# Layer 0 incidence mask and degree count: chunks divided between GpSimd and ScalarE

A Trainium2 kernel in raw Bass, reviewed for correctness before it was run.

## The reference

~~~python
import numpy as np
import jax
import jax.numpy as jnp
def _softmax(x, axis=-1):
    return jax.nn.softmax(x, axis=axis)
def _gelu(x):
    return jax.nn.gelu(x, approximate=True)
def _silu(x):
    return jax.nn.silu(x)
def _sigmoid(x):
    return jax.nn.sigmoid(x)
def _layernorm(x, axis=-1, eps=1e-05):
    m = jnp.mean(x, axis=axis, keepdims=True)
    v = jnp.var(x, axis=axis, keepdims=True)
    return (x - m) / jnp.sqrt(v + eps)
def _scatter_add(tgt, idx, src, axis=0):
    return tgt.at[idx].add(src)
def _segment_sum(src, seg, n):
    return jax.ops.segment_sum(src, seg, n)
kernel_name = 'mk_adj_preln_d4_adj_r2_abf3d5'
def setup_inputs(seed: int=0):
    np.random.seed(seed)
    _w = jnp.asarray
    def _rec_inputs():
        import jax
        import jax.numpy as jnp
        _gk = jax.random.key(seed)
        x = -0.0002928 + 1 * jax.random.normal(jax.random.fold_in(_gk, 1), (3327, 256), jnp.float32)
        _w = (1.0 + jnp.arange(3327, dtype=jnp.float32)) ** (-0.5)
        _w = _w / _w.mean()
        _pij = jnp.clip(0.00240457 * _w[:, None] * _w[None, :], 0.0, 1.0)
        _a = jax.random.uniform(jax.random.fold_in(_gk, 2), (3327, 3327)) < _pij
        _a = jnp.logical_or(_a, jnp.swapaxes(_a, -1, -2))
        _a = jnp.logical_or(_a, jnp.eye(3327, dtype=bool))
        _af = _a.astype(jnp.float32)
        _af = _af * jax.random.uniform(jax.random.fold_in(_gk, 3), (3327, 3327), jnp.float32, 0.05, 5.41998)
        adj = _af
        return (x, adj)
    x, adj = _rec_inputs()
    def _L0_gnn_setup():
        import jax, jax.numpy as jnp
        import numpy as np
        N = 4096
        D = 256
        EPS = 1e-12
        key = jax.random.key(seed)
        k1, k2 = jax.random.split(key)
        cur = jax.random.normal(k1, (N, D), dtype=jnp.float32)
        incidence_m = jax.random.normal(k2, (N, N), dtype=jnp.float32)
        return {'cur': cur, 'incidence_m': incidence_m}
    _L0_gnn_all = _L0_gnn_setup()
    _L0_gnn_in = {k: v for k, v in _L0_gnn_all.items() if k in ()}
    del _L0_gnn_all
    def _L1_gnn_setup():
        import jax, jax.numpy as jnp
        import numpy as np
        N = 3072
        D_IN = 256
        D_OUT = 256
        DENSITY = 0.005
        key = jax.random.key(seed)
        ks = jax.random.split(key, 12)
        x = jax.random.normal(ks[0], (N, D_IN), dtype=jnp.float32)
        adj_a = (jax.random.uniform(ks[1], (N, N)) < DENSITY).astype(jnp.float32)
        adj_b = (jax.random.uniform(ks[2], (N, N)) < DENSITY).astype(jnp.float32)
        W_sa = jax.random.normal(ks[3], (D_IN, D_OUT), dtype=jnp.float32) * (1.414 / np.sqrt(D_IN + D_OUT))
        a_sa = jax.random.normal(ks[4], (1, 2 * D_OUT), dtype=jnp.float32) * (1.414 / np.sqrt(1 + 2 * D_OUT))
        stdv = 1.0 / np.sqrt(D_OUT)
        W_gcnb = jax.random.uniform(ks[5], (D_IN, D_OUT), minval=-stdv, maxval=stdv, dtype=jnp.float32)
        b_gcnb = jax.random.uniform(ks[6], (D_OUT,), minval=-stdv, maxval=stdv, dtype=jnp.float32)
        s = 1.0 / np.sqrt(2 * D_IN)
        Wa = jax.random.uniform(ks[7], (1, 2 * D_IN), minval=-s, maxval=s, dtype=jnp.float32)
        ba = jax.random.uniform(ks[8], (1,), minval=-s, maxval=s, dtype=jnp.float32)
        Wb = jax.random.uniform(ks[9], (1, 2 * D_IN), minval=-s, maxval=s, dtype=jnp.float32)
        bb = jax.random.uniform(ks[10], (1,), minval=-s, maxval=s, dtype=jnp.float32)
        return {'x': x, 'adj_a': adj_a, 'adj_b': adj_b, 'W_sa': W_sa, 'a_sa': a_sa, 'W_gcnb': W_gcnb, 'b_gcnb': b_gcnb, 'Wa': Wa, 'ba': ba, 'Wb': Wb, 'bb': bb}
    _L1_gnn_all = _L1_gnn_setup()
    _L1_gnn_in = {k: v for k, v in _L1_gnn_all.items() if k in ('W_sa', 'a_sa', 'W_gcnb', 'b_gcnb', 'Wa', 'ba', 'Wb', 'bb')}
    del _L1_gnn_all
    def _L2_gnn_setup():
        import jax, jax.numpy as jnp
        import numpy as np
        N = 4096
        D = 256
        key = jax.random.key(seed)
        ks = jax.random.split(key, 6)
        s = 1.0 / np.sqrt(D)
        return {'x': jax.random.normal(ks[0], (N, D), jnp.float32), 'spatial_encoding': jax.random.normal(ks[1], (N, N), jnp.float32), 'edge_encoding': jax.random.normal(ks[2], (N, N), jnp.float32), 'Wq': jax.random.normal(ks[3], (D, D), jnp.float32) * s, 'bq': jnp.zeros((D,), jnp.float32), 'Wk': jax.random.normal(ks[4], (D, D), jnp.float32) * s, 'bk': jnp.zeros((D,), jnp.float32), 'Wv': jax.random.normal(ks[5], (D, D), jnp.float32) * s, 'bv': jnp.zeros((D,), jnp.float32)}
    _L2_gnn_all = _L2_gnn_setup()
    _L2_gnn_in = {k: v for k, v in _L2_gnn_all.items() if k in ('Wq', 'bq', 'Wk', 'bk', 'Wv', 'bv')}
    del _L2_gnn_all
    def _L3_gnn_setup():
        import jax, jax.numpy as jnp
        import numpy as np
        N = 4096
        D = 256
        L = 2
        NEG_SLOPE = 0.01
        def _gat_layer(x, W, adj):
            proj = x @ W
            Wh, Ws = jnp.split(proj, 2, axis=-1)
            scores = Wh @ Ws.T
            a = jax.nn.softmax(scores, axis=-1) * adj
            out = a @ Wh
            out = out + x
            return jax.nn.leaky_relu(out, NEG_SLOPE)
        key = jax.random.key(seed)
        k1, k2, k3 = jax.random.split(key, 3)
        inputs = jax.random.normal(k1, (N, D), dtype=jnp.float32)
        adj = jax.random.randint(k2, (N, N), 0, 2).astype(jnp.float32)
        W_stack = jax.random.normal(k3, (L, D, 2 * D), dtype=jnp.float32) * (1.0 / np.sqrt(D))
        return {'inputs': inputs, 'adj': adj, 'W_stack': W_stack}
    _L3_gnn_all = _L3_gnn_setup()
    _L3_gnn_in = {k: v for k, v in _L3_gnn_all.items() if k in ('W_stack',)}
    del _L3_gnn_all
    return {'x': x, 'adj': adj, 'L1_gnn_W_sa': _L1_gnn_in['W_sa'], 'L1_gnn_a_sa': _L1_gnn_in['a_sa'], 'L1_gnn_W_gcnb': _L1_gnn_in['W_gcnb'], 'L1_gnn_b_gcnb': _L1_gnn_in['b_gcnb'], 'L1_gnn_Wa': _L1_gnn_in['Wa'], 'L1_gnn_ba': _L1_gnn_in['ba'], 'L1_gnn_Wb': _L1_gnn_in['Wb'], 'L1_gnn_bb': _L1_gnn_in['bb'], 'L2_gnn_Wq': _L2_gnn_in['Wq'], 'L2_gnn_bq': _L2_gnn_in['bq'], 'L2_gnn_Wk': _L2_gnn_in['Wk'], 'L2_gnn_bk': _L2_gnn_in['bk'], 'L2_gnn_Wv': _L2_gnn_in['Wv'], 'L2_gnn_bv': _L2_gnn_in['bv'], 'L3_gnn_W_stack': _L3_gnn_in['W_stack']}
def reference(x, adj, L1_gnn_W_sa, L1_gnn_a_sa, L1_gnn_W_gcnb, L1_gnn_b_gcnb, L1_gnn_Wa, L1_gnn_ba, L1_gnn_Wb, L1_gnn_bb, L2_gnn_Wq, L2_gnn_bq, L2_gnn_Wk, L2_gnn_bk, L2_gnn_Wv, L2_gnn_bv, L3_gnn_W_stack):
    import jax
    import jax.numpy as jnp
    def _L0_gnn_ref(cur, incidence_m):
        import jax, jax.numpy as jnp
        import numpy as np
        N = 4096
        D = 256
        EPS = 1e-12
        mask = incidence_m > 0
        head = jax.lax.stop_gradient(mask.astype(incidence_m.dtype))
        head = head / jnp.maximum(jnp.sqrt(jnp.sum(head * head, axis=-1, keepdims=True)), EPS)
        inc = incidence_m + head
        edge_fea = inc @ cur
        edge_degree = jnp.sum(inc, axis=-1, keepdims=True)
        return edge_fea / edge_degree
    def _L1_gnn_ref(x, adj_a, adj_b, W_sa, a_sa, W_gcnb, b_gcnb, Wa, ba, Wb, bb):
        import jax, jax.numpy as jnp
        import numpy as np
        N = 3072
        D_IN = 256
        D_OUT = 256
        DENSITY = 0.005
        type_sum_a = adj_a @ x
        type_sum_b = adj_b @ x
        attn_a = jax.nn.sigmoid(jnp.concatenate([type_sum_a, x], axis=1) @ Wa.T + ba)
        attn_b = jax.nn.sigmoid(jnp.concatenate([type_sum_b, x], axis=1) @ Wb.T + bb)
        h = x @ W_sa
        Hd = h.shape[1]
        s_left = h @ a_sa[0, :Hd]
        s_right = h @ a_sa[0, Hd:]
        scores = s_left[:, None] + s_right[None, :]
        e = jnp.where(adj_a != 0, jnp.exp(-jax.nn.leaky_relu(scores, 0.01)), 0.0)
        attn = e / (jnp.sum(e, axis=1, keepdims=True) + 1e-05)
        x_a = attn @ h
        x_b = adj_b @ (x @ W_gcnb) + b_gcnb
        return jax.nn.sigmoid(attn_a * x_a + attn_b * x_b)
    def _L2_gnn_ref(x, spatial_encoding, edge_encoding, Wq, bq, Wk, bk, Wv, bv):
        import jax, jax.numpy as jnp
        import numpy as np
        N = 4096
        D = 256
        q = x @ Wq.T + bq
        k = x @ Wk.T + bk
        v = x @ Wv.T + bv
        scale = 1.0 / jnp.sqrt(jnp.asarray(q.shape[-1], q.dtype))
        a = q @ k.T * scale + spatial_encoding + edge_encoding
        attn = jax.nn.softmax(a, axis=-1)
        return attn @ v
    def _L3_gnn_ref(inputs, adj, W_stack):
        import jax, jax.numpy as jnp
        import numpy as np
        N = 4096
        D = 256
        L = 2
        NEG_SLOPE = 0.01
        def _gat_layer(x, W, adj):
            proj = x @ W
            Wh, Ws = jnp.split(proj, 2, axis=-1)
            scores = Wh @ Ws.T
            a = jax.nn.softmax(scores, axis=-1) * adj
            out = a @ Wh
            out = out + x
            return jax.nn.leaky_relu(out, NEG_SLOPE)
        x = inputs
        for l in range(W_stack.shape[0]):
            x = _gat_layer(x, W_stack[l], adj)
        return x
    h = jnp.maximum(_layernorm(x, axis=-1), 0.0)
    x = x + _L0_gnn_ref(h, adj)
    h = jnp.maximum(_layernorm(x, axis=-1), 0.0)
    x = x + _L1_gnn_ref(h, adj, adj, L1_gnn_W_sa, L1_gnn_a_sa, L1_gnn_W_gcnb, L1_gnn_b_gcnb, L1_gnn_Wa, L1_gnn_ba, L1_gnn_Wb, L1_gnn_bb)
    h = jnp.maximum(_layernorm(x, axis=-1), 0.0)
    x = x + _L2_gnn_ref(h, adj, adj, L2_gnn_Wq, L2_gnn_bq, L2_gnn_Wk, L2_gnn_bk, L2_gnn_Wv, L2_gnn_bv)
    h = jnp.maximum(_layernorm(x, axis=-1), 0.0)
    x = x + _L3_gnn_ref(h, adj, L3_gnn_W_stack)
    return x
_drawn_inputs = setup_inputs
def setup_inputs(seed=0):
    import zlib
    import numpy as np
    out = dict(_drawn_inputs(seed))
    spreads = {'L2_gnn_bq': (0.0, 0.781), 'L2_gnn_bk': (0.0, 2.0), 'L2_gnn_bv': (0.0, 0.1)}
    factors = {'L1_gnn_W_sa': 4.031, 'L1_gnn_a_sa': 8.0, 'L1_gnn_b_gcnb': 43.302}
    for name, (base, spread) in spreads.items():
        noise = np.random.default_rng([zlib.crc32(name.encode()), seed]).standard_normal(out[name].shape)
        drawn = base * np.exp(spread * noise) if base else spread * noise
        out[name] = jnp.asarray(drawn.astype(out[name].dtype))
    for name, factor in factors.items():
        out[name] = (out[name] * factor).astype(out[name].dtype)
    return out
~~~

## The kernel before

This version passed the check below.

Parts that the change does not touch are left out, as marked.

~~~python
from contextlib import ExitStack
import concourse.bass as bass
from concourse import mybir
P = 128
D = 256
DC = D // P
N = 3327
NB = -(-N // P)
NP = NB * P
CW = 512
NCH = -(-NP // CW)
GSTEPS = 2 * NCH
LN_EPS = 1e-5
SIGMOID_FROM = -87.0
LOW = -3.0e38
F32 = mybir.dt.float32
F32R = mybir.dt.float32r
ALU = mybir.AluOpType
ACT = mybir.ActivationFunctionType
AX = mybir.AxisListType
SCORES_AT = [(0, 1), (2, 3), (4,), (5,), (6,), (), ()]
COUNTS_AT = [(0, 1), (2, 3), (4, 5), (6,), (), (), ()]
assert [c for cs in SCORES_AT for c in cs] == list(range(NCH))
def width(c):
    return min(CW, NP - c * CW)
def live(c):
    return min(CW, N - c * CW)
def cols(c, w):
    return slice(c * CW, c * CW + w)
def wait_past(engine, semaphore, value):
    if isinstance(value, int) and value <= 0:
        return
    engine.wait_ge(semaphore, value)
def blocks(engine, slot):
    pairs = NB // 2
    for k in range(2):
        slot(0, k)
    with engine.Fori(1, pairs - 1) as half:
        for k in range(2):
            slot(half, k)
    for k in range(2):
        slot(pairs - 1, k)
def following(half, k):
    return (half, 1) if k == 0 else (half + 1, 0)
def previous(half, k):
    return (half, 0) if k == 1 else (half - 1, 1)
def chunk_after(half, k, c, steps=NCH, by=1):
    if c + by < steps:
        return half, k, c + by
    return None if is_last(half, k) else (*following(half, k), c + by - steps)
def lanes(period, ring):
    lane = [p % ring for p in range(period)]
    if lane[-1] == lane[0]:
        lane[-1] = (lane[-1] + 1) % ring
    ago = [next(a for a in range(1, period + 1) if lane[(p - a) % period] == lane[p]) for p in range(period)]
    assert min(ago) >= 2
    return lane, ago
AHEAD = 2
TURNS = {(NCH, 2): lanes(2 * NCH, 2), (NCH, 3): lanes(2 * NCH, 3), (GSTEPS, 3): lanes(2 * GSTEPS, 3)}
def stream(half, k, c, steps=NCH, ring=2):
    lane, ago = TURNS[steps, ring]
    return steps * (2 * half + k) + c, lane[steps * k + c], ago[steps * k + c]
def is_last(half, k):
    return isinstance(half, int) and 2 * half + k == NB - 1
def graph_layers(nc, x, adj, eye, w_sa, a_sa, w_gcnb, b_gcnb, gate_w, gate_b, w_q, w_k, w_v, b_q, b_k,
                 b_v, w_stack, out):
    with ExitStack() as ctx:
        def sb(name, shape, dt=F32):
            return ctx.enter_context(nc.sbuf_tensor(name, shape, dt))
        def sem(name):
            return ctx.enter_context(nc.semaphore(name))
        def sems(name):
            return [sem(f"{name}{k}") for k in range(2)]
        ps = ctx.enter_context(nc.psum_tensor("ps", [P, 8, CW], F32))
        score_ps = [ps[:, k, :] for k in range(2)]
# ... lines 76 to 79 left out
        def turned_h_ps(n):
            return ps[:, 6 if n < 2 else 7, 0:D]
        prep_a_ps = [ps[:, 6, 0:D], ps[:, 0, 0:D]]
        prep_b_ps = [ps[:, 7, :], ps[:, 1, :]]
        values = sb("values", [P, NB, 2, D], F32R)
        keys = sb("keys", [P, DC, 2, NP], F32R)
        values2 = keys[:].rearrange("p a b n -> p (a b n)").rearrange("p (j s d) -> p j s d", s=2, d=D)
        row_in = [sb(f"row_in{k}", [P, NP]) for k in range(2)]
        row = [sb(f"row{k}", [P, NP]) for k in range(2)]
        s_right = sb("s_right", [P, NP])
        s_left = sb("s_left", [P, NB, 2])
# ... lines 91 to 102 left out
        side2 = [sb(f"side2{k}", [P, D]) for k in range(2)]
        new_x = [sb(f"new_x{k}", [P, D]) for k in range(2)]
        new_h = [sb(f"new_h{k}", [P, D]) for k in range(2)]
        new_ht = [sb(f"new_ht{k}", [P, DC, P]) for k in range(2)]
        stat = [sb(f"stat{k}", [P, 40]) for k in range(2)]
        part = [sb(f"part{k}", [P, 2, NCH]) for k in range(2)]
        spare = [sb(f"spare{k}", [P, NCH + 1]) for k in range(2)]
        norm_parts = sb("norm_parts", [P, NB, 6])
        norm = sb("norm", [P, NB, 4])
        minus_half = sb("minus_half", [P, NB // 2])
        plus_half = sb("plus_half", [P, 1])
        bias_row = sb("bias_row", [P, D])
        bias_col = sb("bias_col", [P, 2, DC])
        gate_cols = sb("gate_cols", [P, 2, 4])
        gate_bias = sb("gate_bias", [P, 2])
        fold = [sb(f"fold{k}", [P, DC, P]) for k in range(2)]
        sa_cols = weights[:, :, 0:D + 1]
        mix_cols = weights[:, :, D + 1:2 * D + 3]
        right_cols = weights[:, :, 2 * D + 3:2 * D + 3 + P]
        def dram(name, shape):
            return nc.dram_tensor(name, shape, F32, kind="Internal").ap()
        x_mid = [dram(f"x_mid{n}", (NB, P, D)) for n in range(4)]
        h_mid = [dram(f"h_mid{n}", (NB, P, D)) for n in range(3)]
        ht_mid = [dram(f"ht_mid{n}", (NB, P, DC, P)) for n in range(4)]
        adj_rows = adj.rearrange("(b p) n -> b p n", p=P)
        def st(k, a, w=1):
            return stat[k][:, a:a + w]
        consts_in = sem("consts_in")
        consts_set = sem("consts_set")
        out_stored = sems("out_stored")
        shared = {name: sem(name) for name in (
            "prep_hi", "prep_lo",
            "side_done", "sums_read")}
        shared.update({name: sems(name) for name in ("adj_in", "base_in", "ht_in")})
        frame = ["ready", "turned", "hi_done", "lo_done", "multiplied",
                 "chain2"]
        normed = ["var", "rstd"]
        features = ["h_done", "h_turned", "h_out"]
        attention = ["wts_in", "prep_mm", "query_mm", "query_hi", "query_lo",
                     "score_mm", "score_out", "top", "exp_done", "chain"]
        own_pairs = [["stored"], ["stored"], ["stored"], ["stored"], ["extra_in"]]
        own = [
            normed + features + ["prep_var", "prep_rstd", "prep_h", "prep_chain", "raw_done", "count_done",
                                 "inverse", "root", "chain"],
            normed + features + ["wts_in", "wts_set", "prep_mm", "prep_chain", "raw_done", "arg_done",
                                 "exp_done", "left_here", "ts_done", "ts_turned", "ts_out", "mix_mm", "gate_arg",
                                 "gate_exp", "sig_arg", "sig_tanh"],
            normed + features + attention + ["prep_fold", "query_fold"],
            features + attention,
            ["h_out"] + attention,
        ]
        phases = []
        for n in range(5):
            named = {name: sem(f"{name}_{n}") for name in frame + own[n]}
            named.update({name: sems(f"{name}_{n}_") for name in ["prep_in"] + own_pairs[n]})
            phases.append({**shared, **named, "layer": n, "block0": NB * n, "half0": NB // 2 * n,
                           "half1": NB // 2 * (n - 1)})
        block = ctx.enter_context(nc.Block())
        end = (NB // 2 - 1, 1)
        def alone(engine):
            engine.wait_ge(consts_in, 16)
        @block.sync
        def _(sp):
            sp.dma_start(ident[:], eye).then_inc(consts_in, 16)
            def at(array, b):
                if isinstance(b, int):
                    return array[b]
                view = array[bass.ds(b, 1)]
                names = " ".join("cde"[:len(array.shape) - 2])
                return view.rearrange(f"o p {names} -> (o p) {names}")
            def prep_loads(n, ht_from, h_from=None):
                s = phases[n]
                for k in range(2):
                    sp.dma_start(row_in[k][:], adj_rows[k]).then_inc(s["adj_in"][k], 16)
                def slot(half, k):
                    b = 2 * half + k
                    wait_past(sp, s["prep_mm"], b - 1)
                    sp.dma_start(ht_in[k][:], at(ht_from, b)).then_inc(s["prep_in"][k], 16)
                    if h_from is not None:
                        sp.dma_start(values[:, bass.ds(b, 1), 1, :].rearrange("p o d -> p (o d)").bitcast(F32),
                                     at(h_from, b)).then_inc(s["prep_in"][k], 16)
                blocks(sp, slot)
            def layer_loads(n, base_from, ht_from, stores, adj_freed, adj_per, extra_from=None):
                s = phases[n]
                def load_adj(half, k):
                    sp.wait_ge(adj_freed(s), adj_per * (2 * half + k - 1))
                    sp.dma_start(row_in[k][:], at(adj_rows, 2 * half + k)).then_inc(s["adj_in"][k], 16)
                def load_ht(half, k):
                    if n in (2, 3, 4):
# ... lines 192 to 195 left out
                def store(half, k):
                    b = 2 * half + k
                    sp.wait_ge(s["h_out"], b + 1)
                    if n == 4:
                        sp.dma_start(at(out, b), new_x[k][:]).then_inc(out_stored[k], 16)
                        return
                    for tile, array in stores:
                        sp.dma_start(at(array, b), tile[k][:]).then_inc(s["stored"][k], 16)
                sp.wait_ge(s["prep_lo"], NB + s["block0"])
                for k in range(2):
                    if ht_from is not None:
                        load_ht(0, k)
                def slot(half, k):
# ... lines 209 to 217 left out
                    if isinstance(half, int) and b == 0:
                        return
                    prev = (half, 0) if k == 1 else (half - 1, 1)
                    store(*prev)
# ... lines 222 to 226 left out
            for k in range(2):
                for part_of in range(2):
                    sp.dma_start(row[k][:, part_of * 7 * D:(7 + part_of * 6) * D].rearrange("p (b d) -> p b d", d=D),
                                 x[k * NB // 2 + part_of * 7:k * NB // 2 + 7 + part_of * 6].rearrange("b p d -> p b d"))\
                      .then_inc(phases[0]["prep_in"][k], 16)
            for k in range(2):
                sp.dma_start(row_in[k][:], adj_rows[k]).then_inc(phases[0]["adj_in"][k], 16)
            layer_loads(0, x, None, [(new_x, x_mid[0]), (new_h, h_mid[0]), (new_ht, ht_mid[0])],
                        lambda s: s["ready"], NCH)
# ... lines 236 to 245 left out
            layer_loads(1, x_mid[0], ht_mid[0], [(new_x, x_mid[1]), (new_ht, ht_mid[1])],
                        lambda s: s["turned"], GSTEPS)
            s = phases[2]
            for i, w in enumerate((w_q, w_k, w_v)):
# ... lines 250 to 269 left out
        def _(pe):
            pe.wait_ge(consts_in, 16)
            def turn(s, src, g, c, source_ready):
                value, j, ago = g
                wait_past(pe, s["lo_done"], value - ago + 1)
                source_ready()
                for i in range(width(c) // P):
                    mm = pe.transpose(turn_ps[j][:, i * P:(i + 1) * P], src[:, c * CW + i * P:c * CW + (i + 1) * P],
                                      ident[:])
                mm.then_inc(s["turned"], 1)
            def multiply(s, bank, vals, g, c):
                value, j, _ = g
                pe.wait_ge(s["lo_done"], value + 1)
                for i in range(width(c) // P):
                    jb = c * (CW // P) + i
                    pe.matmul(bank, turned_hi[j][:, i * P:(i + 1) * P],
# ... lines 286 to 298 left out
            def turn_row(s, half, k, c, ring=2):
                turn(s, row[k], stream(half, k, c, ring=ring), c,
                     lambda: pe.wait_ge(s["ready"], NCH * (2 * half + k) + c + 1))
            def layer0(half, k):
# ... lines 303 to 329 left out
            def turn_step(half, k, g):
                if g < NCH:
                    turn(s, row_in[k], stream(half, k, g, GSTEPS, 3), g,
                         lambda: pe.wait_ge(s["adj_in"][k], 16 * (half + 1 + s["half0"])))
                else:
                    turn(s, row[k], stream(half, k, g, GSTEPS, 3), g - NCH,
                         lambda: pe.wait_ge(s["ready"], NCH * (2 * half + k) + g - NCH + 1))
            def layer1(half, k):
# ... lines 338 to 375 left out
            for n in (2, 3, 4):
# ... lines 377 to 404 left out
                def scores(half, k, c):
# ... lines 406 to 408 left out
                    wait_past(pe, s["score_out"], NCH * b + c - 1)
                    w = width(c)
                    for i in range(DC):
                        for q, side_of_key in ((query_hi, 0), (query_hi, 1), (query_lo, 0)):
                            mm = pe.matmul(score_ps[j][:, 0:w], q[k][:, i, :], keys[:, i, side_of_key, cols(c, w)],
                                           start=(i == 0 and q is query_hi and side_of_key == 0),
                                           stop=(i == DC - 1 and q is query_lo))
# ... lines 416 to 426 left out
                            for a in SCORES_AT[c]:
                                scores(*following(half, k), a)
                        if after := chunk_after(half, k, c):
                            turn_row(s, *after)
                        multiply(s, sum_ps[k], values, stream(half, k, c), c)
                        if c == 4 and not (isinstance(half, int) and b == 0) and n < 4:
                            turn_h(s, *previous(half, k))
                        if c == 5 and not (isinstance(half, int) and half == NB // 2 - 1):
                            query(half + 1, k)
                blocks(pe, attend)
                if n < 4:
                    turn_h(s, NB // 2 - 1, 1)
        @block.scalar
        def _(act):
            def hi_part(s, g, c):
                value, j, ago = g
                act.wait_ge(s["turned"], value + 1)
                wait_past(act, s["multiplied"], value - ago + 1)
                act.activation(turned_hi[j][:, 0:width(c)], turn_ps[j][:, 0:width(c)], ACT.Copy)\
                   .then_inc(s["hi_done"], 1)
            def side_copy(s, half, k):
                b = 2 * half + k
                steps = GSTEPS if s["layer"] == 1 else NCH
                act.wait_ge(s["multiplied"], steps * (b + 1))
                wait_past(act, s["sums_read"], b - 1 + s["block0"])
                if s["layer"] == 1:
                    act.activation(new_h[k][:], score_ps[k][:, D:2 * D], ACT.Copy)
                act.activation(side[k][:], sum_ps[k][:, D:2 * D], ACT.Copy).then_inc(s["side_done"], 1)
            def ht_copy(s, half, k):
                b = 2 * half + k
                act.wait_ge(s["h_turned"], b + 1)
                stores = {0: 3, 1: 2, 2: 3, 3: 2}[s["layer"]]
                wait_past(act, s["stored"][k], 16 * stores * half)
                act.activation(new_ht[k][:].rearrange("p c n -> p (c n)"), turned_h_ps(s["layer"]), ACT.Copy)\
                   .then_inc(s["h_out"], 1)
            s = phases[0]
            half_nb = NB // 2
            for k in range(2):
                act.wait_ge(s["prep_h"], k + 1)
                act.activation(values[:, k * half_nb:(k + 1) * half_nb, 0, :],
                               row[k][:].rearrange("p (b d) -> p b d", d=D), ACT.Relu).then_inc(s["prep_hi"], half_nb)
            def count(half, k, c):
                act.wait_ge(s["raw_done"], NCH * (2 * half + k) + c + 1)
                act.activation(row[k][:, cols(c, width(c))], row[k][:, cols(c, width(c))], ACT.Copy,
                               accum_out=part[k][:, 0, c:c + 1]).then_inc(s["count_done"], 1)
            for c in range(NCH):
                count(0, 0, c)
            def layer0(half, k):
                b = 2 * half + k
                for c in range(NCH):
                    if after := chunk_after(half, k, c, by=AHEAD):
                        hi_part(s, stream(*after, ring=3), after[2])
                    if not is_last(half, k):
                        for a in COUNTS_AT[c]:
                            count(*following(half, k), a)
                    if not (isinstance(half, int) and b == 0):
                        if c == 0:
                            side_copy(s, *previous(half, k))
                        if c == 5:
                            ht_copy(s, *previous(half, k))
            for c in range(AHEAD):
                hi_part(s, stream(0, 0, c, ring=3), c)
            blocks(act, layer0)
            side_copy(s, NB // 2 - 1, 1)
            ht_copy(s, NB // 2 - 1, 1)
            s = phases[1]
            def prep1(half, k):
                b = 2 * half + k
                act.wait_ge(s["prep_in"][k], 32 * (half + 1))
                alone(act)
                act.activation(values[:, bass.ds(b, 1), 0, :].rearrange("p o d -> p (o d)"),
                               values[:, bass.ds(b, 1), 1, :].rearrange("p o d -> p (o d)").bitcast(F32), ACT.Copy)
                act.wait_ge(s["prep_mm"], b + 1)
                alone(act)
                act.activation(s_right[:, bass.ds(b * P, P)], prep_a_ps[k][:, 0:P], ACT.Copy)
                act.activation(values2[:, bass.ds(b, 1), 0, :].rearrange("p o d -> p (o d)"),
                               prep_b_ps[k][:, 0:D], ACT.Copy).then_inc(s["prep_hi"], 1)
            blocks(act, prep1)
            act.wait_ge(s["prep_lo"], NB + s["block0"])
            def positive_part(half, k, c):
                b = 2 * half + k
                if c == 0:
                    act.wait_ge(s["left_here"], b + 1)
                wait_past(act, s["turned"], GSTEPS * (b - 2) + NCH + c + 1)
                act.activation(row[k][:, cols(c, width(c))], s_right[:, cols(c, width(c))], ACT.Relu,
                               bias=st(k, 26), scale=99.0).then_inc(s["raw_done"], 1)
            def exponential(half, k, c):
                b = 2 * half + k
                act.wait_ge(s["arg_done"], NCH * b + c + 1)
                act.activation(row[k][:, cols(c, width(c))], row[k][:, cols(c, width(c))], ACT.Exp,
                               bias=st(k, 27), scale=-0.01).then_inc(s["exp_done"], 1)
            for c in range(NCH):
# ... lines 519 to 521 left out
            def ts_copy(half, k):
                act.wait_ge(s["ts_turned"], 2 * half + k + 1)
                act.activation(fold[k][:].rearrange("p c n -> p (c n)"), small_ps, ACT.Copy).then_inc(s["ts_out"], 1)
            def gate_exp(half, k):
                act.wait_ge(s["gate_arg"], 2 * half + k + 1)
# ... lines 527 to 560 left out
            for n in (2, 3, 4):
                s = phases[n]
                def prep(half, k):
# ... lines 564 to 572 left out
                    alone(act)
                    act.activation(keys[:, :, 0, bass.ds(b * P, P)], key_src, ACT.Copy)
                    act.activation(values[:, bass.ds(b, 1), 0, :].rearrange("p o d -> p (o d)"), value_src,
                                   ACT.Copy).then_inc(s["prep_hi"], 1)
                blocks(act, prep)
                def query_hi_part(half, k):
                    b = 2 * half + k
                    wait_past(act, s["score_mm"], NCH * (b - 1))
                    if n == 2:
                        act.wait_ge(s["query_fold"], b + 1)
                        act.activation(query_hi[k], fold[k][:], ACT.Copy, scale=1.0 / 32)\
                           .then_inc(s["query_hi"], 1)
                    else:
                        act.wait_ge(s["query_mm"], b + 1)
                        act.activation(query_hi[k], small_ps.rearrange("p (c n) -> p c n", c=DC), ACT.Copy)\
                           .then_inc(s["query_hi"], 1)
                query_hi_part(0, 0)
                query_hi_part(0, 1)
                def exponential(half, k, c):
                    b = 2 * half + k
                    if c == 0:
                        act.wait_ge(s["top"], b + 1)
                    act.activation(row[k][:, cols(c, live(c))], row[k][:, cols(c, live(c))], ACT.Exp,
                                   bias=st(k, 1), accum_out=part[k][:, 1, c:c + 1])\
                       .then_inc(s["ready"] if n == 2 else s["exp_done"], 1)
                def attend(half, k):
# ... lines 599 to 621 left out
        def _(dve):
# ... lines 623 to 631 left out
            def lo_part(s, g, c):
# ... lines 633 to 635 left out
                dve.tensor_tensor(turned_lo[j][:, 0:width(c)], turn_ps[j][:, 0:width(c)],
                                  turned_hi[j][:, 0:width(c)].bitcast(F32), ALU.subtract).then_inc(s["lo_done"], 1)
            def take_wait(k, column):
                dve.memset(spare[k][:, column:column + 1], 0.0)
# ... lines 640 to 651 left out
            for k in range(2):
# ... lines 653 to 659 left out
                of_k = slice(k * half_nb, (k + 1) * half_nb)
                dve.tensor_scalar(norm[:, of_k, 2], norm[:, of_k, 1], LN_EPS, None, ALU.add).then_inc(s["prep_var"], 1)
            for k in range(2):
                dve.wait_ge(s["prep_rstd"], k + 1)
                for j in range(half_nb):
                    b = k * half_nb + j
                    last = dve.tensor_scalar(row[k][:, j * D:(j + 1) * D], row[k][:, j * D:(j + 1) * D],
                                             norm[:, b, 0:1], norm[:, b, 3:4], ALU.subtract, ALU.mult)
                last.then_inc(s["prep_h"], 1)
            for k in range(2):
                dve.wait_ge(s["prep_hi"], (k + 1) * half_nb)
# ... lines 671 to 674 left out
            def degree_count(half, k):
                b = 2 * half + k
                dve.wait_ge(s["count_done"], NCH * (b + 1))
                dve.tensor_reduce(st(k, 14), part[k][:, 0, :], AX.X, ALU.add).then_inc(s["inverse"], 1)
            def inverse_norm(half, k):
                b = 2 * half + k
# ... lines 681 to 684 left out
            def incidence(half, k, c):
                w = width(c)
                dve.scalar_tensor_tensor(out=row[k][:, cols(c, w)], in0=row[k][:, cols(c, w)], scalar=st(k, 16),
                                         in1=row_in[k][:, cols(c, w)], op0=ALU.mult, op1=ALU.add,
                                         accum_out=part[k][:, 1, c:c + 1]).then_inc(s["ready"], 1)
            def epilogue0(half, k):
                b = 2 * half + k
# ... lines 692 to 694 left out
                dve.wait_ge(s["side_done"], b + 1 + s["block0"])
                dve.wait_ge(s["base_in"][k], 16 * (half + 1 + s["half0"]))
                wait_stores(s, 3, half, k)
                dve.tensor_tensor(new_x[k][:], sum_ps[k][:, 0:D], side[k][:], ALU.add).then_inc(s["sums_read"], 1)
# ... lines 699 to 760 left out
            def masked(half, k, c):
                b = 2 * half + k
                w = width(c)
                dve.wait_ge(s["adj_in"][k], 16 * (half + 1 + s["half0"]))
                dve.wait_ge(s["exp_done"], NCH * b + c + 1)
                dve.scalar_tensor_tensor(out=row[k][:, cols(c, w)], in0=row_in[k][:, cols(c, w)], scalar=0.0,
                                         in1=row[k][:, cols(c, w)], op0=ALU.not_equal, op1=ALU.mult,
                                         accum_out=part[k][:, 0, c:c + 1]).then_inc(s["ready"], 1)
            def left(half, k):
                dve.tensor_scalar(st(k, 26, 2), s_left[:, bass.ds(2 * half + k, 1), :]
# ... lines 771 to 805 left out
            def result1(half, k):
                b = 2 * half + k
                link = chained(s["chain2"], PER1 * b + 9)
                dve.wait_ge(s["sig_tanh"], b + 1)
                dve.wait_ge(s["base_in"][k], 16 * (half + 1 + s["half0"]))
                link(dve.tensor_scalar(new_x[k][:], side[k][:], 0.5, 0.5, ALU.mult, ALU.add))
                link(dve.tensor_tensor(new_x[k][:], new_x[k][:], base[k][:], ALU.add))
# ... lines 813 to 842 left out
            for n in (2, 3, 4):
                s = phases[n]
                if n == 2:
                    dve.wait_ge(s["wts_in"], 6 * 16)
                    for k in range(2):
                        dve.memset(row[k][:, N:NP], 0.0)
                def prep(half, k):
                    b = 2 * half + k
# ... lines 851 to 885 left out
                def score_out(half, k, c):
# ... lines 887 to 889 left out
                    dve.wait_ge(s["score_mm"], NCH * b + c + 1)
                    wait_past(dve, s["turned"], NCH * (b - 2) + c + 1)
                    top = part[k][:, 0, c:c + 1]
                    if n == 2:
                        dve.wait_ge(s["adj_in"][k], 16 * (half + 1 + s["half0"]))
                        take_wait(k, c)
                        dve.tensor_tensor_reduce(row[k][:, cols(c, w)], score_ps[j][:, 0:w],
                                                 row_in[k][:, cols(c, w)], 2.0, LOW, ALU.add, ALU.max, top)\
                           .then_inc(s["score_out"], 1)
                    else:
                        dve.tensor_scalar(row[k][:, cols(c, w)], score_ps[j][:, 0:w], 1.0, LOW, ALU.mult,
                                          ALU.max, accum_out=top).then_inc(s["score_out"], 1)
                def row_top(half, k):
                    b = 2 * half + k
                    dve.wait_ge(s["score_out"], NCH * (b + 1))
                    link = chained(s["chain"], b)
                    link(dve.tensor_reduce(st(k, 0), part[k][:, 0, :], AX.X, ALU.max))
                    dve.tensor_scalar(st(k, 1), st(k, 0), -1.0, None, ALU.mult).then_inc(s["top"], 1)
                def weigh(half, k, c):
                    b = 2 * half + k
                    w = live(c)
                    if n == 2:
                        return
                    dve.wait_ge(s["exp_done"], NCH * b + c + 1)
                    dve.wait_ge(s["adj_in"][k], 16 * (half + 1 + s["half0"]))
                    dve.tensor_tensor(row[k][:, cols(c, w)], row[k][:, cols(c, w)], row_in[k][:, cols(c, w)],
                                      ALU.mult).then_inc(s["ready"], 1)
                for k in range(2):
# ... lines 918 to 926 left out
                def epilogue(half, k):
                    b = 2 * half + k
                    link = chained(s["chain2"], {2: 6, 3: 3, 4: 4}[n] * b)
                    link(dve.tensor_reduce(st(k, 17), part[k][:, 1, :], AX.X, ALU.add))
                    link(dve.reciprocal(st(k, 18), st(k, 17)))
                    dve.wait_ge(s["side_done"], b + 1 + s["block0"])
                    dve.wait_ge(s["base_in"][k], 16 * (half + 1 + s["half0"]))
                    if n < 4:
                        wait_stores(s, {2: 3, 3: 2}[n], half, k)
# ... lines 936 to 942 left out
                    if n == 2:
                        variance(link, new_x[k][:], k, s["var"])
                        return
                    leaky = dve.scalar_tensor_tensor(out=new_x[k][:], in0=new_x[k][:], scalar=0.01,
                                                     in1=new_x[k][:], op0=ALU.mult, op1=ALU.max)
                    if n == 3:
                        leaky.then_inc(s["h_done"], 1)
                        return
                    link(leaky)
                    dve.wait_ge(s["extra_in"][k], 16 * (half + 1))
# ... lines 953 to 957 left out
                            for a in SCORES_AT[c]:
                                score_out(*following(half, k), a)
                            if NCH - 1 in SCORES_AT[c]:
                                row_top(*following(half, k))
                        if c + 2 < NCH:
                            weigh(half, k, c + 2)
                        elif not is_last(half, k):
                            weigh(*following(half, k), c + 2 - NCH)
                        if after := chunk_after(half, k, c):
                            lo_part(s, stream(*after), after[2])
                        if not (isinstance(half, int) and b == 0):
                            if c == 1:
                                epilogue(*previous(half, k))
                            if c == 3 and n == 2:
                                epilogue_h(s, *previous(half, k), 6)
                        if c == 5 and not (isinstance(half, int) and half == NB // 2 - 1):
                            if n == 2:
                                query_fold_part(half + 1, k)
                            query_lo_part(half + 1, k)
                blocks(dve, attend)
                epilogue(*end)
                if n == 2:
                    epilogue_h(s, *end, 6)
        @block.gpsimd
        def _(pool):
            pool.wait_ge(consts_set, 2)
            def rstd(arg, done):
                def slot(half, k):
                    pool.wait_ge(arg, 2 * half + k + 1)
                    nc.gpsimd.tensor_tensor(st(k, 13), st(k, 12), minus_half[:, 0:1], ALU.pow).then_inc(done, 1)
                return slot
            s = phases[0]
            for k in range(2):
                of_k = slice(k * NB // 2, (k + 1) * NB // 2)
                pool.wait_ge(s["prep_var"], k + 1)
                nc.gpsimd.tensor_tensor(norm[:, of_k, 3], norm[:, of_k, 2], minus_half[:], ALU.pow)\
                  .then_inc(s["prep_rstd"], 1)
            def mask(half, k):
                b = 2 * half + k
                pool.wait_ge(s["adj_in"][k], 16 * (half + 1 + s["half0"]))
                wait_past(pool, s["turned"], NCH * (b - 1))
                nc.gpsimd.tensor_tensor(spare[k][:, 0:1], minus_half[:, 0:1], minus_half[:, 0:1], ALU.add)
                for c in range(NCH):
                    nc.gpsimd.tensor_scalar(row[k][:, cols(c, width(c))], row_in[k][:, cols(c, width(c))], 0.0, None,
                                            ALU.is_gt).then_inc(s["raw_done"], 1)
            def root(half, k):
                pool.wait_ge(s["inverse"], 2 * half + k + 1)
                nc.gpsimd.tensor_tensor(st(k, 15), st(k, 14), plus_half[:], ALU.pow).then_inc(s["root"], 1)
            norm0 = rstd(s["var"], s["rstd"])
            def layer0(half, k):
                if not is_last(half, k):
                    mask(*following(half, k))
                if not (isinstance(half, int) and 2 * half + k == 0):
                    norm0(*previous(half, k))
                if not is_last(half, k):
                    root(*following(half, k))
            pool.wait_ge(s["prep_lo"], NB)
            mask(0, 0)
            root(0, 0)
            blocks(pool, layer0)
            norm0(*end)
            s = phases[1]
            norm1 = rstd(s["var"], s["rstd"])
            def add_right(half, k):
                b = 2 * half + k
                for c in range(NCH):
                    pool.wait_ge(s["raw_done"], NCH * b + c + 1)
                    nc.gpsimd.tensor_tensor(row[k][:, cols(c, width(c))], row[k][:, cols(c, width(c))],
                                            s_right[:, cols(c, width(c))], ALU.add).then_inc(s["arg_done"], 1)
            def layer1(half, k):
                if not is_last(half, k):
                    add_right(*following(half, k))
                if not (isinstance(half, int) and 2 * half + k == 0):
                    norm1(*previous(half, k))
            add_right(0, 0)
            blocks(pool, layer1)
            norm1(*end)
            s = phases[2]
            blocks(pool, rstd(s["var"], s["rstd"]))
def kernel(x, adj, L1_gnn_W_sa, L1_gnn_a_sa, L1_gnn_W_gcnb, L1_gnn_b_gcnb, L1_gnn_Wa, L1_gnn_ba, L1_gnn_Wb,
           L1_gnn_bb, L2_gnn_Wq, L2_gnn_bq, L2_gnn_Wk, L2_gnn_bk, L2_gnn_Wv, L2_gnn_bv, L3_gnn_W_stack):
    import numpy as np
    import concourse.bacc as bacc
    from concourse.bass_utils import run_bass_kernel_spmd
    nc = bacc.Bacc("TRN2", target_bir_lowering=False, num_devices=1)
    def plain(a):
        return np.ascontiguousarray(np.asarray(a))
    x, adj = plain(x), plain(adj)
    x_pad = np.zeros((NP, D), x.dtype)
# ... lines 1047 to 1051 left out
    def on_all(a):
        return plain(np.tile(plain(a).reshape(1, -1), (P, 1)))
    def by_feature(a):
        return plain(plain(a).reshape(-1, P).T)
    arrays = {
        "in_x": x_pad.reshape(NB, P, D),
# ... lines 1058 to 1073 left out
    args = [nc.dram_tensor(name, a.shape, mybir.dt.from_np(a.dtype), kind="ExternalInput").ap()
            for name, a in arrays.items()]
    out = nc.dram_tensor("out", (NB, P, D), F32, kind="ExternalOutput").ap()
    graph_layers(nc, *args, out)
    result = run_bass_kernel_spmd(nc, [arrays], core_ids=[0])
    return result.results[0]["out"].reshape(NP, D)[:N]
~~~

## The change

Layer 0 turns each adjacency row block into a 0/1 mask and counts its ones before the incidence row is formed. GpSimd used to build all seven mask chunks and ScalarE only counted them. The change leaves chunks 0 to 3 on GpSimd and lets ScalarE build chunks 4 to 6 itself, with a Relu of the adjacency followed by a Sign whose accumulator output gives the count. The counting order in `COUNTS_AT` is rearranged so that ScalarE works on its own chunks while GpSimd prepares the others.

~~~diff
--- before.py
+++ after.py
@@ -18,9 +18,10 @@
 ALU = mybir.AluOpType
 ACT = mybir.ActivationFunctionType
 AX = mybir.AxisListType
 SCORES_AT = [(0, 1), (2, 3), (4,), (5,), (6,), (), ()]
-COUNTS_AT = [(0, 1), (2, 3), (4, 5), (6,), (), (), ()]
+MASKS_POOL = 4
+COUNTS_AT = [(4,), (5, 0), (6, 1), (2, 3), (), (), ()]
 assert [c for cs in SCORES_AT for c in cs] == list(range(NCH))
 def width(c):
     return min(CW, NP - c * CW)
 def live(c):
@@ -141,9 +142,9 @@
         attention = ["wts_in", "prep_mm", "query_mm", "query_hi", "query_lo",
                      "score_mm", "score_out", "top", "exp_done", "chain"]
         own_pairs = [["stored"], ["stored"], ["stored"], ["stored"], ["extra_in"]]
         own = [
-            normed + features + ["prep_var", "prep_rstd", "prep_h", "prep_chain", "raw_done", "count_done",
+            normed + features + ["prep_var", "prep_rstd", "prep_h", "prep_chain", "raw_done", "relu_done", "count_done",
                                  "inverse", "root", "chain"],
             normed + features + ["wts_in", "wts_set", "prep_mm", "prep_chain", "raw_done", "arg_done",
                                  "exp_done", "left_here", "ts_done", "ts_turned", "ts_out", "mix_mm", "gate_arg",
                                  "gate_exp", "sig_arg", "sig_tanh"],
@@ -465,13 +466,23 @@
                 act.wait_ge(s["prep_h"], k + 1)
                 act.activation(values[:, k * half_nb:(k + 1) * half_nb, 0, :],
                                row[k][:].rearrange("p (b d) -> p b d", d=D), ACT.Relu).then_inc(s["prep_hi"], half_nb)
             def count(half, k, c):
-                act.wait_ge(s["raw_done"], NCH * (2 * half + k) + c + 1)
-                act.activation(row[k][:, cols(c, width(c))], row[k][:, cols(c, width(c))], ACT.Copy,
-                               accum_out=part[k][:, 0, c:c + 1]).then_inc(s["count_done"], 1)
-            for c in range(NCH):
-                count(0, 0, c)
+                b = 2 * half + k
+                tile = row[k][:, cols(c, width(c))]
+                if c < MASKS_POOL:
+                    act.wait_ge(s["raw_done"], MASKS_POOL * b + c + 1)
+                    act.activation(tile, tile, ACT.Copy, accum_out=part[k][:, 0, c:c + 1])\
+                       .then_inc(s["count_done"], 1)
+                    return
+                act.wait_ge(s["adj_in"][k], 16 * (half + 1 + s["half0"]))
+                wait_past(act, s["turned"], NCH * (b - 1))
+                act.activation(tile, row_in[k][:, cols(c, width(c))], ACT.Relu).then_inc(s["relu_done"], 1)
+                act.wait_ge(s["relu_done"], (NCH - MASKS_POOL) * b + c - MASKS_POOL + 1)
+                act.activation(tile, tile, ACT.Sign, accum_out=part[k][:, 0, c:c + 1])\
+                   .then_inc(s["count_done"], 1)
+            for a in [c for cs in COUNTS_AT for c in cs]:
+                count(0, 0, a)
             def layer0(half, k):
                 b = 2 * half + k
                 for c in range(NCH):
                     if after := chunk_after(half, k, c, by=AHEAD):
@@ -996,9 +1007,9 @@
                 b = 2 * half + k
                 pool.wait_ge(s["adj_in"][k], 16 * (half + 1 + s["half0"]))
                 wait_past(pool, s["turned"], NCH * (b - 1))
                 nc.gpsimd.tensor_tensor(spare[k][:, 0:1], minus_half[:, 0:1], minus_half[:, 0:1], ALU.add)
-                for c in range(NCH):
+                for c in range(MASKS_POOL):
                     nc.gpsimd.tensor_scalar(row[k][:, cols(c, width(c))], row_in[k][:, cols(c, width(c))], 0.0, None,
                                             ALU.is_gt).then_inc(s["raw_done"], 1)
             def root(half, k):
                 pool.wait_ge(s["inverse"], 2 * half + k + 1)
~~~

## The check

The check is the build for the chip, then a run in the instruction-level simulator with its race detector on. The run must end, and the outputs must be finite and agree with the reference within bounds. The ways it can end:

A. it passes
B. a data race: two accesses to the same memory (SBUF, PSUM or DRAM) that nothing orders, a PSUM bank conflict among them
C. a semaphore race: a wait that different increments can meet, or an increment or clear that is not ordered with a wait and can change what the wait sees
D. deadlock or hang: instructions wait on each other for ever, whether the build finds the cycle, the simulator stops, or the run times out
E. NaN or inf turns up in an output or on the way
F. wrong values: finite, but they differ from the reference by more than the check allows
G. a read of memory that was never written or still holds another tile's data, or an access out of bounds
H. the build refuses the kernel: no space, an operand or instruction that the hardware rules do not allow, or a check of the builder such as low-precision accumulation
I. the chip stops the program with an error

## The review, before the run

Sizes: N=3327, NB=26, NP=3328, NCH=7. Chunk 6 is 256 wide. The flattened `COUNTS_AT` order is 4, 5, 0, 6, 1, 2, 3, so every chunk appears once per block.

**Row buffer at the start of layer 0 (least trust).** Before block 0, `row[0]` and `row[1]` do not hold masks. They hold the normalised x, 13 blocks of 256 columns each, which fills all 3328 columns. ScalarE reads them into the high half of `values` and raises `prep_hi`. VectorE then does `dve.wait_ge(s["prep_hi"], (k + 1) * half_nb)` and makes the low half. Its body is not shown, but the unrounded features exist only in `row[k]`, so it must read `row[k]` before raising `prep_lo`.

The old code protected that read indirectly. GpSimd does `pool.wait_ge(s["prep_lo"], NB)` before `mask(0, 0)`, and every ScalarE count waited on `raw_done` from that mask. ScalarE itself has no `prep_lo` wait in layer 0.

Now the first call is `count(0, 0, 4)`:
- It takes the new branch and waits for `adj_in[0]` >= 16. That is a DMA issued at the start of the kernel and independent of `prep_lo`.
- `wait_past(act, s["turned"], NCH * (b - 1))` has value -7 and returns without a wait.
- The Relu then writes `row[0]` columns 2048 to 2559. `count(0, 0, 5)` does the same for 2560 to 3071.
- Only the third call, chunk 0, waits on `raw_done` and so inherits `prep_lo`. Chunk 6 follows it and is covered.

ScalarE's earlier `prep_h` waits order only VectorE's normalisation, not its later low-part read. Nothing therefore orders VectorE's read of `row[0]` with the Relu writes of chunks 4 and 5.

The overlap is also plausible in time. VectorE starts the k=0 low part about when ScalarE runs the k=1 high part. Both are about 3328 elements per partition, and the Trainium skill's overview gives VectorE 0.96 GHz against ScalarE's 1.2 GHz. ScalarE can reach chunk 4 while VectorE is still reading. An overwritten value would also spoil the low half of `values`, but the race comes first.

**Row buffer in steady state.** For block b, ScalarE waits `turned` >= 7(b-1), so PE has read block b-2. The earlier `hi_part` waits are already at least that far. Safe.

**row_in reuse.** The load of b+2 waits for `ready` of block b. That follows `incidence`, which follows `count_done`, which follows the Relu. Safe.

**part[k] column 0.** Block b writes it after `turned` of b-2, which is behind that block's `degree_count`. Safe.

**Relu to Sign on one engine.** `relu_done` is waited at 3b + c - 3, which is 3b+1, 3b+2 and 3b+3 for chunks 4, 5 and 6. Calls come in that order, and the total is 78. Safe.

**raw_done.** There are four increments per block, and waits run to 4b + c + 1 for c of 0 to 3. They match. `count_done` still rises seven per block, so `degree_count` is unchanged.

**Deadlock.** ScalarE at slot b needs `adj_in` of b+1, which needs `ready` of b-1. That was reached long before, and GpSimd's mask has the same need. No cycle found.

**Semaphores.** The visible lists come to about 141 with the new one, under the 256 on the core, of which some are reserved.

**Numerics.** Relu leaves the non-negative adjacency as it is, and Sign gives 1 or 0. Padded columns must be zero, as `is_gt` already needed for the count. The result is the same mask.

**Build.** These are ordinary fp32 SBUF activations with the same accumulator output as before. The only small doubt is whether the Sign member is accepted.

Chances: A 6%, B 85%, C 2%, D 1%, E 1%, F 3%, G 1%, H 1%, I 0%.

Forecast: B

## The result

The version failed with a data race.

~~~text
RaceCondition: Single-core race (core 0)
WRITE(row0) without proper synchronization with prior op READ(row0) which is Activation instruction #1, but this WRITE is only synchronized with Activation instructions through #0.
Prior Instruction I-6300 : ACT Activation out=[dt.float32r@values_set:[[13312, 128], [512, 13], [1, 256]]] in=[dt.float32@row0_set:[[3328, 128], [1, 3328]], 0, 1, 0] func=ActivationFunctionType.Relu  update:S[prep_hi]+=13
Current Instruction I-6304 : ACT Activation wait:S[adj_in0]>=16 out=[dt.float32@row0_set+2048:[[3328, 128], [1, 512]]] in=[dt.float32@row_in0_set+2048:[[3328, 128], [1, 512]], 0, 1, 0] func=ActivationFunctionType.Relu  update:S[relu_done_0]++1
~~~

## The repair

A later version passed the same check. Against the failing version:

~~~diff
--- before.py
+++ after.py
@@ -474,18 +474,19 @@
                     act.activation(tile, tile, ACT.Copy, accum_out=part[k][:, 0, c:c + 1])\
                        .then_inc(s["count_done"], 1)
                     return
                 act.wait_ge(s["adj_in"][k], 16 * (half + 1 + s["half0"]))
                 wait_past(act, s["turned"], NCH * (b - 1))
                 act.activation(tile, row_in[k][:, cols(c, width(c))], ACT.Relu).then_inc(s["relu_done"], 1)
                 act.wait_ge(s["relu_done"], (NCH - MASKS_POOL) * b + c - MASKS_POOL + 1)
                 act.activation(tile, tile, ACT.Sign, accum_out=part[k][:, 0, c:c + 1])\
                    .then_inc(s["count_done"], 1)
+            act.wait_ge(s["prep_lo"], NB)
             for a in [c for cs in COUNTS_AT for c in cs]:
                 count(0, 0, a)
             def layer0(half, k):
                 b = 2 * half + k
                 for c in range(NCH):
                     if after := chunk_after(half, k, c, by=AHEAD):
                         hi_part(s, stream(*after, ring=3), after[2])
                     if not is_last(half, k):
                         for a in COUNTS_AT[c]:
~~~

## Why

The fault is the new branch of `count` as the first calls of layer 0 use it. ScalarE writes into `row[0]` without waiting for the earlier users of that buffer.

Before block 0, `row[k]` holds normalised features. ScalarE's first Activation copies them through Relu into `values` for k=0 and raises `prep_hi` by 13. This is the printed prior instruction I-6300, which reads all 3328 columns of `row0`. It is also the first activation that ScalarE's code issues, so the tool's "#1" fits it, and "through #0" reads as no earlier ScalarE activation being covered.

The flattened `COUNTS_AT` starts with 4, so `count(0, 0, 4)` comes first.
- Its branch waits for `s["adj_in"][k]` at `16 * (half + 1 + s["half0"])`, which is 16 here.
- The `turned` wait has the value 7 × (0 − 1) = −7, and `wait_past` returns without waiting.
- The Relu then writes `row0` from column 4 × 512 = 2048, 512 wide. I-6304 shows exactly this: wait `adj_in0` ≥ 16, output at offset 2048, update `relu_done_0`.

The adjacency DMA has nothing to do with `prep_hi`. No chain leads from the completion of I-6300 to the start of I-6304. Both are on ScalarE, and the detector did not take program order on that engine as ordering.

The earlier version had such a chain. ScalarE's read raised `prep_hi`, VectorE waited for it, and GpSimd ran `pool.wait_ge(s["prep_lo"], NB)` before `mask(0, 0)`. That mask raised `raw_done`, on which every count waited. Moving chunks 4 to 6 off GpSimd cut this chain for chunk 4, and also for chunk 5, which is second in the order. Chunk 0 comes third and waits on `raw_done`, so chunk 6 after it is behind the chain.

Block 1 also gets no `turned` wait, since 7 × 0 = 0. Its first count follows `hi_part` of block 0 in ScalarE's code. That waits on `turned`, which lies behind `ready`, the degree of block 0 and therefore `raw_done`. So only block 0 was open.

The repair is the single line `act.wait_ge(s["prep_lo"], NB)` before the first counts. The value 26 is the one GpSimd already waited for. VectorE waits for `prep_hi` at 13 and 26 in its low-part loop, so both ScalarE feature reads lie behind that value if, as it seems, the left-out lines of that loop raise `prep_lo`. If, as GpSimd's wait implies, VectorE raises `prep_lo` after using `row`, its reads lie behind it too. The line thus restores a real order, and it stands once, outside the loop. It is the whole repair: no other line differs, so the split of the chunks, `relu_done`, the Sign accumulation and the new counting order pass the check as they were.

What is not settled: VectorE's low-part reads are in lines left out, and one report is printed. Whether the tool would also have reported a VectorE read against the same write is not known.

## On a chip

The reported pair alone probably does no harm, since the Trainium skill's PSUM page calls ScalarE's queue strict FIFO and a whole activation on `row[1]` lies between the read and the write; no run on a chip shows this. The same missing wait also leaves VectorE's inferred low-part read of `row[0]` free to run while ScalarE overwrites columns 2048 to 3071, and the skill's architecture page says engines run in parallel and are ordered only by semaphores, so the low half of `values` could come out wrong. That danger rests on the code and on a read in lines left out.

## The review in hindsight

The forecast of B was right. The deciding step was following the first call, `count(0, 0, 4)`, with its real values: `adj_in` at 16, a `turned` value of −7 that waits for nothing, and a `raw_done` chain that is inherited only from the third call on. It also named columns 2048 to 2559, which the message confirms as offset 2048, width 512.

There is one real flaw. The review named VectorE's low-part read as the other side of the race, while the tool named ScalarE's own read. The review had that read in view: "ScalarE reads them into the high half of `values` and raises `prep_hi`". It then went straight to VectorE and did not ask what orders ScalarE's own read with the later write. In the same text it credited the Relu to Sign pair with a semaphore, `relu_done`, which hinted that same-engine accesses here are guarded by waits. The missing wait is the same in both accounts.

## What to carry to other kernels

When work moves from one engine to another, list every wait the old path carried, including those it inherited through the producer's semaphore, and check that the new path still has each one. Trace the first trip by value: a guard computed from the block number can be zero or negative there and wait for nothing, just when a buffer still holds data of an earlier phase. Reordering calls can also put an unguarded one ahead of the one that carried the order. Do not count on program order alone to order an engine's earlier read with its own later write for this race detector: on ScalarE it did not here.
